# A change to a kernel

A Trainium2 kernel in Tile for eight cores. Each change is traced through the code before it is run; then its result is given, and at the end why.

## The inputs

From the reference program:

~~~python
kernel_name = 'mk_flamingo_gated_d1_seqx_r4_a90fb8'
~~~

The reference program's inputs, by name, type and shape, before any split over the cores:

~~~text
x: bfloat16 [2, 1024, 256]
ctx_1024: bfloat16 [2, 77, 256]
g_xattn: bfloat16 [1]
g_ffn: bfloat16 [1]
L0_xattn_Wq: bfloat16 [256, 256]
L0_xattn_bq: bfloat16 [256]
L0_xattn_Wk: bfloat16 [256, 256]
L0_xattn_bk: bfloat16 [256]
L0_xattn_Wv: bfloat16 [256, 256]
L0_xattn_bv: bfloat16 [256]
L0_xattn_Wo: bfloat16 [256, 256]
L0_xattn_bo: bfloat16 [256]
L0_ffn_Wg: bfloat16 [256, 8]
L0_ffn_W1: bfloat16 [8, 256, 512]
L0_ffn_W2: bfloat16 [8, 256, 512]
L0_ffn_W3: bfloat16 [8, 512, 256]
~~~

## The kernel

This version passes the check below. Lines that stand in the diff are not repeated here, as marked.

~~~python
# ... lines 1 to 230 stand in the diff
~~~

## The check

Each version is built for the chip and then run in the instruction-level simulator with its race detector on. The run must end, and the outputs must be finite and agree with the reference within bounds. A version can fail by a data race, a semaphore race, a deadlock, NaN or inf, wrong values, a read of memory that it has not written, or a refusal by the build. The simulator fills memory that was never written with NaN and refuses most reads of bytes that still belong to an earlier tile. Tile gives a tile its slot at its first write; tiles of one tag take their slots in the order in which the code first writes them, while other ready work may be reordered; a deadlock over slots is found when the kernel is built.

## Change 1, to the kernel above

~~~diff
--- before.py
+++ after.py
@@ -1,230 +1,482 @@
-import numpy as np
 import concourse.bass as bass
-from concourse import mybir
-F32, F16, BF = mybir.dt.float32, mybir.dt.float16, mybir.dt.bfloat16
+from concourse import dve_ops, mybir
+from concourse.libnrt import PhysicalAddress, get_dma_mask_from_physical, logical_to_physical_core_id
+from concourse.kernels.custom_comms.operand import DstId, remote_transfer
+F32, F16, BF, I32 = mybir.dt.float32, mybir.dt.float16, mybir.dt.bfloat16, mybir.dt.int32
 ACT = mybir.ActivationFunctionType
 ALU = mybir.AluOpType
 AX = mybir.AxisListType
+PE, AC, DV, PL = mybir.EngineType.PE, mybir.EngineType.Activation, mybir.EngineType.DVE, mybir.EngineType.Pool
 def input_shard_spec():
     return {
         "x": ("core_a", ("core_b", "hbm"), None),
         "ctx_1024": ("core_a", None, None),
     }
+def phys(lg, parity):
+    return logical_to_physical_core_id(lg, parity, trn_type="TRN2")
 def kernel(tc, ins, outs):
     nc = tc.nc
     out = outs[0]
     x, ctx = ins["x"], ins["ctx_1024"]
-    S = 77
+    S, SP = 77, 80
     I = lambda n: ins["L0_" + n]
     mm = nc.tensor.matmul
-    const = np.zeros((128, 128 + 8), np.float32)
-    const[:, :128] = np.eye(128)
-    for p in range(128):
-        const[p, 128 + p // 16] = 0.25
-    cdram = nc.inline_tensor(const, name="consts")
+    TK = [slice(0, 128), slice(128, 256)]
+    ENG = {PE, AC, DV, PL}
     with (
         tc.sbuf_pool(name="sb", bufs=1) as sb,
         tc.sbuf_pool(name="wk", bufs=2) as wk,
-        tc.psum_pool(name="ps", bufs=8) as psp,
+        tc.psum_pool(name="pa", bufs=1) as psa,
     ):
-        def bank(dt=F32, n=512):
-            return psp.tile([128, n], dt, tag="b", name="b")
-        x_sb = sb.tile([128, 2, 256], BF, name="x_sb")
-        ctx_sb = sb.tile([S, 256], BF, name="ctx_sb")
-        cst = sb.tile([128, 136], F32, name="cst")
-        Wk = sb.tile([128, 2, 256], BF, name="Wk_")
-        Wv = sb.tile([128, 2, 256], BF, name="Wv_")
-        Wq = sb.tile([128, 2, 256], BF, name="Wq_")
-        Wo = sb.tile([128, 2, 256], BF, name="Wo_")
-        Wg = sb.tile([128, 2, 8], BF, name="Wg_")
-        bqk = sb.tile([128, 2, 2], BF, name="bqk")
-        bvo = sb.tile([128, 2, 256], BF, name="bvo")
-        gts = sb.tile([128, 2], BF, name="gts")
-        W1 = sb.tile([128, 8, 2, 512], BF, name="W1_")
-        W2 = sb.tile([128, 8, 2, 512], BF, name="W2_")
-        W3 = sb.tile([128, 8, 4, 256], BF, name="W3_")
+        def T(shape, dt, name):
+            return sb.tile(shape, dt, name=name)
+        acc = psa.tile([128, 512], F32, name="acc")
+        py2 = [psa.tile([128, 2, 256], F32, name=f"py{i}") for i in range(2)]
+        x_sb, ctx_sb = T([128, 2, 256], BF, "x_sb"), T([S, 256], BF, "ctx_sb")
+        Wk, Wv, Wq, Wo = (T([128, 2, 256], BF, n) for n in ("Wk_", "Wv_", "Wq_", "Wo_"))
+        Wg = T([128, 2, 9], BF, "Wg_")
+        bqk, bvo, gts = T([4, 128], BF, "bqk"), T([128, 2, 256], BF, "bvo"), T([128, 2], BF, "gts")
+        W1, W2, W3 = T([128, 8, 2, 512], BF, "W1_"), T([128, 8, 2, 512], BF, "W2_"), T([128, 8, 4, 256], BF, "W3_")
+        idh, tri, ones, wz = (T([128, 128], F16, n) for n in ("idh", "tri", "ones", "wz"))
+        hm8, hm = T([128, 8], F16, "hm8"), T([128, 8, SP], F16, "hm")
+        ioti, iotr = T([128, 256], I32, "ioti"), T([128, 256], F16, "iotr")
+        iotpi, iotp = T([128, 4], I32, "iotpi"), T([128, 4], F32, "iotp")
+        epsc, zero8 = T([128, 1], F32, "epsc"), T([128, 8], F32, "zero8")
+        Va = T([S, 16, 17], F16, "Va")
+        st, mv, rs = T([128, 4, 6], F32, "st"), T([128, 4, 2], F32, "mv"), T([128, 4], F32, "rs")
+        xn, xnT, xTr = T([128, 2, 256], F16, "xn"), T([128, 2, 2, 128], F16, "xnT"), T([128, 2, 2, 128], BF, "xTr")
+        qT, cT = T([128, 2, 2, 128], F16, "qT"), T([128, 2, S], F16, "cT")
+        bqkT, kt, Kbd = T([128, 4], F32, "bqkT"), T([128, 2, SP], F16, "kt"), T([128, 2, 8, SP], F16, "Kbd")
+        nm_, PT = T([128, 2, 16], BF, "nm_"), T([S, 2, 16, 128], F16, "PT")
+        x1, yn, tg = T([128, 2, 256], F16, "x1"), T([128, 2, 256], F16, "yn"), T([128, 2], F32, "tg")
+        WoT, boT = T([128, 2, 256], BF, "WoT"), T([128, 2, 128], BF, "boT")
+        Phi, Plo, ncs, lgX = T([128, 2, 9], F16, "Phi"), T([128, 2, 9], F16, "Plo"), T([128, 8], F32, "ncs"), T([128, 2, 9], F32, "lgX")
+        l9, lgt, top = T([128, 2, 9], F32, "l9"), T([128, 2, 8], F32, "lgt"), T([128, 2, 8], F32, "top")
+        M, R1 = T([128, 2, 8], F16, "M"), T([128, 2, 8], F32, "R1")
+        cnti, basei, cum = T([1, 8], I32, "cnti"), T([1, 8], I32, "basei"), T([128, 8], F32, "cum")
+        G, gm, GA = T([128, 2, 8], F32, "G"), T([128, 2, 2], F32, "gm"), T([128, 2, 2], F16, "GA")
+        m1, th, hit = T([128, 2, 8], F32, "m1"), T([128, 2], F32, "th"), T([128, 2], F32, "hit")
+        wA, wAh = T([128, 2, 2], F32, "wA"), T([128, 2, 2], F16, "wAh")
+        gsb, wsb = T([128, 2, 256], F16, "gsb"), T([128, 2, 256], F16, "wsb")
+        ypk, ysb = T([128, 2, 768], BF, "ypk"), T([128, 4, 256], BF, "ysb")
+        mine = T([128, 2, 256], BF, "mine")
+        every = [T([128, 8, 256], BF, f"every{t}") for t in range(2)]
         kc = lambda w: w.rearrange("(c p) n -> p c n", p=128)
-        nc.sync.dma_start(out=x_sb[:], in_=x[0].rearrange("(p t) d -> p t d", t=2))
-        nc.scalar.dma_start(out=ctx_sb[:], in_=ctx[0])
-        nc.gpsimd.dma_start(out=cst[:], in_=cdram[:, :])
-        nc.scalar.dma_start(out=Wk[:], in_=kc(I("xattn_Wk")[:, :]))
-        nc.sync.dma_start(out=Wv[:], in_=kc(I("xattn_Wv")[:, :]))
-        nc.sync.dma_start(out=Wq[:], in_=kc(I("xattn_Wq")[:, :]))
-        nc.scalar.dma_start(out=gts[:, 0:1], in_=ins["g_xattn"][:].partition_broadcast(128))
-        nc.scalar.dma_start(out=gts[:, 1:2], in_=ins["g_ffn"][:].partition_broadcast(128))
-        nc.scalar.dma_start(out=bqk[:, 0, :], in_=I("xattn_bq")[:].rearrange("(c p) -> p c", p=128))
-        nc.scalar.dma_start(out=bqk[:, 1, :], in_=I("xattn_bk")[:].rearrange("(c p) -> p c", p=128))
-        nc.gpsimd.dma_start(out=bvo[:, 0, :], in_=I("xattn_bv")[:].partition_broadcast(128))
-        nc.gpsimd.dma_start(out=bvo[:, 1, :], in_=I("xattn_bo")[:].partition_broadcast(128))
-        nc.sync.dma_start(out=Wo[:], in_=kc(I("xattn_Wo")[:, :]))
-        nc.sync.dma_start(out=Wg[:], in_=kc(I("ffn_Wg")[:, :]))
-        for e in range(8):
-            nc.sync.dma_start(out=W1[:, e], in_=kc(I("ffn_W1")[e]))
-            nc.sync.dma_start(out=W2[:, e], in_=kc(I("ffn_W2")[e]))
-            nc.sync.dma_start(out=W3[:, e], in_=kc(I("ffn_W3")[e]))
-        tg = sb.tile([128, 2], F32, name="tg")
-        nc.scalar.activation(tg[:], gts[:], ACT.Tanh)
-        idh = sb.tile([128, 128], F16, name="idh")
-        nc.vector.tensor_copy(idh[:], cst[:, 0:128])
-        idb = sb.tile([128, 128], BF, name="idb")
-        nc.vector.tensor_copy(idb[:], cst[:, 0:128])
-        bqkf = sb.tile([128, 2, 2], F32, name="bqkf")
-        nc.vector.tensor_copy(bqkf[:], bqk[:])
-        epsc = sb.tile([128, 1], F32, name="epsc")
-        nc.vector.memset(epsc[:], 1e-5)
-        cT = sb.tile([128, 2, S], BF, name="cT")
-        for c in range(2):
-            p = bank(BF, 1024)
-            nc.tensor.transpose(p[:, 0:S], ctx_sb[:, c * 128:(c + 1) * 128], idb[:S, :S])
-            nc.vector.tensor_copy(cT[:, c, :], p[:, 0:S])
-        Kbd = sb.tile([128, 2, 8, S], F16, name="Kbd")
-        for m in range(2):
-            p = bank()
-            for c in range(2):
-                mm(p[:, 0:S], lhsT=Wk[:, c, m * 128:(m + 1) * 128], rhs=cT[:, c, :], start=c == 0, stop=c == 1)
-            kt = wk.tile([128, S], F32, name="kt")
-            nc.vector.tensor_scalar(kt[:], p[:, 0:S], bqkf[:, 1, m:m + 1], None, ALU.add)
-            nc.vector.tensor_tensor(
-                out=Kbd[:, m],
-                in0=kt[:].unsqueeze(1).to_broadcast([128, 8, S]),
-                in1=cst[:, 128:136].unsqueeze(2).to_broadcast([128, 8, S]),
-                op=ALU.mult)
-        Va = sb.tile([S, 16, 17], F16, name="Va")
-        nc.vector.memset(Va[:], 1.0)
-        p = bank()
-        for c in range(2):
-            mm(p[:S, 0:256], lhsT=cT[:, c, :], rhs=Wv[:, c, :], start=c == 0, stop=c == 1)
-        nc.vector.tensor_tensor(
-            out=Va[:, :, 0:16], in0=p[:S, 0:256].rearrange("p (h d) -> p h d", d=16),
-            in1=bvo[:S, 0, :].rearrange("p (h d) -> p h d", d=16), op=ALU.add)
-        def layernorm(src, dst, nm):
-            st = wk.tile([128, 2, 6], F32, name="st" + nm)
-            mv = wk.tile([128, 2, 2], F32, name="mv" + nm)
-            rs = wk.tile([128, 2], F32, name="rs" + nm)
-            for t in range(2):
-                nc.vector.bn_stats(st[:, t, :], src[:, t, :])
-                nc.vector.bn_aggr(mv[:, t, :], st[:, t, :])
-            nc.scalar.activation(rs[:], mv[:, :, 1], ACT.Ln, bias=epsc[:])
-            nc.scalar.activation(rs[:], rs[:], ACT.Exp, scale=-0.5)
-            for t in range(2):
-                nc.vector.tensor_scalar(dst[:, t, :], src[:, t, :], mv[:, t, 0:1], rs[:, t:t + 1], ALU.subtract, ALU.mult)
-        def transpose_tok(src, dst):
-            for t in range(2):
-                p = bank(F16, 1024)
-                for c in range(2):
-                    nc.tensor.transpose(p[:, c * 128:(c + 1) * 128], src[:, t, c * 128:(c + 1) * 128], idh[:])
-                nc.vector.tensor_copy(dst[:, :, t * 128:(t + 1) * 128], p[:, 0:256].rearrange("p (c n) -> p c n", c=2))
-        xn = sb.tile([128, 2, 256], F16, name="xn")
-        layernorm(x_sb, xn, "1")
-        xnT = sb.tile([128, 2, 256], F16, name="xnT")
-        transpose_tok(xn, xnT)
-        xr = sb.tile([128, 2, 256], F32, name="xr")
-        for t in range(2):
-            nc.vector.scalar_tensor_tensor(
-                out=xr[:, t, :], in0=bvo[:, 1, :], scalar=tg[:, 0:1], in1=x_sb[:, t, :], op0=ALU.mult, op1=ALU.add)
-        qT = sb.tile([128, 2, 256], F16, name="qT")
-        for m in range(2):
-            p = bank()
-            for c in range(2):
-                mm(p[:, 0:256], lhsT=Wq[:, c, m * 128:(m + 1) * 128], rhs=xnT[:, c, :], start=c == 0, stop=c == 1)
-            nc.vector.tensor_scalar(qT[:, m, :], p[:, 0:256], bqkf[:, 0, m:m + 1], None, ALU.add)
-        nm_ = sb.tile([128, 2, 16], BF, name="nm_")
-        x1 = sb.tile([128, 2, 256], F32, name="x1")
-        for t in range(2):
-            tk = slice(t * 128, (t + 1) * 128)
-            for g in range(4):
+        def evac(eng, dst, src):
+            if eng == "a":
+                nc.scalar.activation(dst, src, ACT.Identity)
+            else:
+                nc.vector.tensor_copy(dst, src)
+        with (
+            tc.psum_pool(name="ps", bufs=5) as psp,
+            tc.manual_schedule(engines=ENG),
+        ):
+            def bank():
+                return psp.tile([128, 512], F32, tag="b", name="b")
+            def dummies(n):
+                for _ in range(n):
+                    mm(acc[:, 0:128], lhsT=wz[:], rhs=wz[:], start=True, stop=True)
+            nc.sync.dma_start(out=x_sb[:], in_=x[0].rearrange("(t p) d -> p t d", t=2))
+            nc.scalar.dma_start(out=ctx_sb[:], in_=ctx[0])
+            nc.scalar.preload_act_table_set("natural_log_exp_and_others")
+            nc.sync.dma_start(out=Wk[:], in_=kc(I("xattn_Wk")[:, :]))
+            nc.sync.dma_start(out=Wq[:], in_=kc(I("xattn_Wq")[:, :]))
+            nc.gpsimd.dma_start(out=bqk[2:4, :], in_=I("xattn_bk")[:].rearrange("(c p) -> c p", p=128))
+            nc.gpsimd.dma_start(out=bqk[0:2, :], in_=I("xattn_bq")[:].rearrange("(c p) -> c p", p=128))
+            nc.sync.dma_start(out=Wo[:], in_=kc(I("xattn_Wo")[:, :]))
+            nc.sync.dma_start(out=Wv[:], in_=kc(I("xattn_Wv")[:, :]))
+            nc.sync.dma_start(out=Wg[:, :, 0:8], in_=kc(I("ffn_Wg")[:, :]))
+            for e in range(8):
+                nc.sync.dma_start(out=W1[:, e], in_=kc(I("ffn_W1")[e]))
+                nc.sync.dma_start(out=W2[:, e], in_=kc(I("ffn_W2")[e]))
+                nc.sync.dma_start(out=W3[:, e], in_=kc(I("ffn_W3")[e]))
+            nc.vector.memset(wz[:], 0.0)
+            nc.vector.memset(ones[:], 1.0)
+            nc.vector.memset(hm8[:], 0.25)
+            nc.vector.memset(epsc[:], 1e-5)
+            nc.vector.memset(zero8[:], 0.0)
+            nc.vector.memset(Wg[:, :, 8:9], 1.0 / 256)
+            nc.vector.memset(Va[:], 1.0)
+            for i in range(2):
+                nc.vector.memset(py2[i][:], 0.0)
+            nc.gpsimd.affine_select(out=idh[:], in_=ones[:], compare_op=ALU.is_equal, fill=0.0, base=0,
+                                    pattern=[[-1, 128]], channel_multiplier=1)
+            nc.gpsimd.affine_select(out=hm8[:], in_=hm8[:], compare_op=ALU.is_ge, fill=0.0, base=0,
+                                    pattern=[[-16, 8]], channel_multiplier=1)
+            nc.gpsimd.affine_select(out=hm8[:], in_=hm8[:], compare_op=ALU.is_ge, fill=0.0, base=15,
+                                    pattern=[[16, 8]], channel_multiplier=-1)
+            nc.gpsimd.dma_start(out=bvo[:, 1, :], in_=I("xattn_bo")[:].partition_broadcast(128))
+            nc.gpsimd.dma_start(out=bvo[:, 0, :], in_=I("xattn_bv")[:].partition_broadcast(128))
+            nc.gpsimd.dma_start(out=gts[:, 0:1], in_=ins["g_xattn"][:].partition_broadcast(128))
+            nc.gpsimd.dma_start(out=gts[:, 1:2], in_=ins["g_ffn"][:].partition_broadcast(128))
+            nc.gpsimd.affine_select(out=tri[:], in_=ones[:], compare_op=ALU.is_ge, fill=0.0, base=0,
+                                    pattern=[[1, 128]], channel_multiplier=-1)
+            nc.gpsimd.iota(ioti[:], pattern=[[1, 256]], base=1, channel_multiplier=0)
+            nc.gpsimd.iota(iotpi[:], pattern=[[128, 4]], base=1, channel_multiplier=1)
+            nc.gpsimd.tensor_copy(iotr[:], ioti[:])
+            nc.gpsimd.tensor_copy(iotp[:], iotpi[:])
+            nc.scalar.activation(hm[:], hm8[:].unsqueeze(2).to_broadcast([128, 8, SP]), ACT.Identity)
+            dummies(18)
+            def stats(i, src):
+                nc.vector.bn_stats(st[:, i, :], src)
+                nc.vector.bn_aggr(mv[:, i, :], st[:, i, :])
+            def rstd(i):
+                nc.scalar.activation(rs[:, i:i + 1], mv[:, i, 1:2], ACT.Ln, bias=epsc[:])
+                nc.scalar.activation(rs[:, i:i + 1], rs[:, i:i + 1], ACT.Exp, scale=-0.5)
+            def norm(i, src, dst):
+                nc.vector.tensor_scalar(dst, src, mv[:, i, 0:1], rs[:, i:i + 1], ALU.subtract, ALU.mult)
+            def transp(src):
+                p = bank()
+                for c in range(2):
+                    mm(p[:, c * 128:(c + 1) * 128], lhsT=src[:, c * 128:(c + 1) * 128], rhs=idh[:], start=True, stop=True)
+                return p
+            def Q_mm(t):
+                p = bank()
+                for m in range(2):
+                    for c in range(2):
+                        mm(p[:, m * 128:(m + 1) * 128], lhsT=Wq[:, c, m * 128:(m + 1) * 128], rhs=xnT[:, t, c, :], start=c == 0, stop=c == 1)
+                nc.scalar.activation(qT[:, t, 0, :], p[:, 0:128], ACT.Identity, bias=bqkT[:, 0:1])
+                nc.vector.tensor_scalar(qT[:, t, 1, :], p[:, 128:256], bqkT[:, 1:2], None, ALU.add)
+            def smax(t, g):
                 p = bank()
                 m, h0 = g // 2, (g % 2) * 4
-                mm(p[:, 0:4 * S], lhsT=qT[:, m, tk], rhs=Kbd[:, m, h0:h0 + 4, :].rearrange("p h k -> p (h k)"), start=True, stop=True)
+                mm(p[:, 0:4 * S].rearrange("p (h k) -> p h k", k=S), lhsT=qT[:, t, m, :], rhs=Kbd[:, m, h0:h0 + 4, 0:S], start=True, stop=True)
                 nc.vector.tensor_reduce(
                     nm_[:, t, 4 * g:4 * g + 4], p[:, 0:4 * S].rearrange("p (h k) -> p h k", k=S), AX.X, ALU.max, negate=True)
-        for t in range(2):
-            tk = slice(t * 128, (t + 1) * 128)
-            PT = wk.tile([S, 16, 128], F16, name="PT")
-            av = bank()
-            for g in range(4):
+            def probs(t, g):
                 p = bank()
                 m, h0 = g // 2, (g % 2) * 4
                 for j in range(4):
                     h = 4 * g + j
                     sl = slice(j * 128, (j + 1) * 128)
-                    mm(p[:S, sl], lhsT=Kbd[:, m, h0 + j, :], rhs=qT[:, m, tk], start=True, stop=False)
-                    mm(p[:S, sl], lhsT=nm_[:, t, h:h + 1].to_broadcast([128, S]), rhs=idb[:], start=False, stop=True)
-                nc.scalar.activation(PT[:, 4 * g:4 * g + 4, :].rearrange("p h k -> p (h k)"), p[:S, :], ACT.Exp)
+                    mm(p[:S, sl], lhsT=Kbd[:, m, h0 + j, 0:S], rhs=qT[:, t, m, :], start=True, stop=False)
+                    mm(p[:S, sl], lhsT=nm_[:, t, h:h + 1].to_broadcast([128, S]), rhs=idh[:], start=False, stop=True)
+                nc.scalar.activation(PT[:, t, 4 * g:4 * g + 4, :].rearrange("p h k -> p (h k)"), p[:S, :], ACT.Exp)
+            def av_mm(t, g, av):
                 for j in range(4):
                     h = 4 * g + j
-                    mm(av[:, h * 17:(h + 1) * 17], lhsT=PT[:, h, :], rhs=Va[:, h, :], start=True, stop=True)
-            av3 = av[:, 0:272].rearrange("p (h d) -> p h d", d=17)
-            rc = wk.tile([128, 16], F32, name="rc")
-            nc.vector.reciprocal(rc[:], av3[:, :, 16])
-            o = wk.tile([128, 256], F16, name="o")
-            nc.vector.tensor_tensor(out=o[:].rearrange("p (h d) -> p h d", d=16), in0=av3[:, :, 0:16],
-                                    in1=rc[:].unsqueeze(2).to_broadcast([128, 16, 16]), op=ALU.mult)
-            pt = bank(F16, 1024)
-            for c in range(2):
-                nc.tensor.transpose(pt[:, c * 128:(c + 1) * 128], o[:, c * 128:(c + 1) * 128], idh[:])
-            oT = wk.tile([128, 256], F16, name="oT")
-            nc.vector.tensor_copy(oT[:], pt[:, 0:256])
-            po = bank()
-            for c in range(2):
-                mm(po[:, 0:256], lhsT=oT[:, c * 128:(c + 1) * 128], rhs=Wo[:, c, :], start=c == 0, stop=c == 1)
-            nc.vector.scalar_tensor_tensor(out=x1[:, t, :], in0=po[:, 0:256], scalar=tg[:, 0:1], in1=xr[:, t, :],
-                                           op0=ALU.mult, op1=ALU.add)
-        yn = sb.tile([128, 2, 256], F16, name="yn")
-        layernorm(x1, yn, "2")
-        ynT = sb.tile([128, 2, 256], F16, name="ynT")
-        transpose_tok(yn, ynT)
-        lgt = sb.tile([128, 2, 8], F32, name="lgt")
-        w = sb.tile([128, 2, 8], F16, name="w")
-        for t in range(2):
+                    mm(av[:, h * 17:(h + 1) * 17], lhsT=PT[:, t, h, :], rhs=Va[:, h, :], start=True, stop=True)
+            def o_part(av):
+                av3 = av[:, 0:272].rearrange("p (h d) -> p h d", d=17)
+                rc = wk.tile([128, 16], F32, name="rc")
+                nc.vector.reciprocal(rc[:], av3[:, :, 16])
+                o = wk.tile([128, 256], F16, name="o")
+                nc.vector.tensor_tensor(out=o[:].rearrange("p (h d) -> p h d", d=16), in0=av3[:, :, 0:16],
+                                        in1=rc[:].unsqueeze(2).to_broadcast([128, 16, 16]), op=ALU.mult)
+                return o
+            def oT_part(o, eng):
+                p = transp(o)
+                oT = wk.tile([128, 256], F16, name="oT")
+                evac(eng, oT[:], p[:, 0:256])
+                return oT
+            def logits_mm(oT):
+                p = bank()
+                for c in range(2):
+                    mm(p[:, 0:9], lhsT=boT[:, c, :], rhs=Wg[:, c, :], start=c == 0, stop=False)
+                for c in range(2):
+                    for i, P in enumerate((Phi, Plo)):
+                        mm(p[:, 0:9], lhsT=oT[:, c * 128:(c + 1) * 128], rhs=P[:, c, :], start=False, stop=c == 1 and i == 1)
+                return p
+            def top2(t, p):
+                nc.vector.scalar_tensor_tensor(out=l9[:, t, :], in0=p[:, 0:9], scalar=tg[:, 0:1], in1=lgX[:, t, :], op0=ALU.mult, op1=ALU.add)
+                nc.vector.scalar_tensor_tensor(out=lgt[:, t, :], in0=ncs[:], scalar=l9[:, t, 8:9], in1=l9[:, t, 0:8], op0=ALU.mult, op1=ALU.add)
+                nc.vector.max(top[:, t, :], lgt[:, t, :])
+                nc.vector.tensor_scalar(M[:, t, :], lgt[:, t, :], top[:, t, 1:2], None, ALU.is_ge)
+            def x1_mm(oT):
+                p = bank()
+                mm(p[:, 0:256], lhsT=idh[:], rhs=bvo[:, 1, :], start=True, stop=False)
+                for c in range(2):
+                    mm(p[:, 0:256], lhsT=oT[:, c * 128:(c + 1) * 128], rhs=Wo[:, c, :], start=False, stop=c == 1)
+                return p
+            def x1_ev(t, p):
+                nc.vector.scalar_tensor_tensor(out=x1[:, t, :], in0=p[:, 0:256], scalar=tg[:, 0:1], in1=x_sb[:, t, :],
+                                               op0=ALU.mult, op1=ALU.add)
+            stats(0, x_sb[:, 0, :])
             p = bank()
             for c in range(2):
-                mm(p[:, 0:8], lhsT=ynT[:, c, t * 128:(t + 1) * 128], rhs=Wg[:, c, :], start=c == 0, stop=c == 1)
-            nc.vector.tensor_copy(lgt[:, t, :], p[:, 0:8])
-            top = wk.tile([128, 8], F32, name="top")
-            nc.vector.max(top[:], lgt[:, t, :])
-            d = wk.tile([128, 1], F32, name="d")
-            nc.vector.tensor_tensor(out=d[:], in0=top[:, 0:1], in1=top[:, 1:2], op=ALU.subtract)
-            th = wk.tile([128, 1], F32, name="th")
-            nc.scalar.activation(th[:], d[:], ACT.Tanh, scale=0.5)
-            p1 = wk.tile([128, 2], F32, name="p1")
-            nc.vector.tensor_scalar(p1[:, 0:1], th[:], 0.5, 0.5, ALU.mult, ALU.add)
-            nc.vector.tensor_scalar(p1[:, 1:2], th[:], -0.5, 0.5, ALU.mult, ALU.add)
-            ma = wk.tile([128, 8], F32, name="ma")
-            nc.vector.tensor_scalar(ma[:], lgt[:, t, :], top[:, 0:1], p1[:, 0:1], ALU.is_equal, ALU.mult)
-            mb = wk.tile([128, 8], F32, name="mb")
-            nc.vector.tensor_scalar(mb[:], lgt[:, t, :], top[:, 1:2], p1[:, 1:2], ALU.is_equal, ALU.mult)
-            nc.vector.tensor_tensor(out=w[:, t, :], in0=ma[:], in1=mb[:], op=ALU.add)
-        acc = bank()
-        for e in range(8):
-            wb = bank()
+                mm(p[:, c * S:(c + 1) * S], lhsT=ctx_sb[:, c * 128:(c + 1) * 128], rhs=idh[:S, :S], start=True, stop=True)
+            nc.vector.tensor_copy(cT[:].rearrange("p c n -> p (c n)"), p[:, 0:2 * S])
+            rstd(0)
+            stats(1, x_sb[:, 1, :])
+            rstd(1)
+            norm(0, x_sb[:, 0, :], xn[:, 0, :])
+            pxr = [transp(x_sb[:, t, :]) for t in range(2)]
+            evac("a", xTr[:, 0].rearrange("p c n -> p (c n)"), pxr[0][:, 0:256])
+            pk = bank()
+            for m in range(2):
+                for c in range(2):
+                    mm(pk[:, m * S:(m + 1) * S], lhsT=Wk[:, c, m * 128:(m + 1) * 128], rhs=cT[:, c, :], start=c == 0, stop=c == 1)
+            pb = bank()
+            mm(pb[:, 0:4], lhsT=bqk[:], rhs=idh[:4, :4], start=True, stop=True)
+            nc.vector.tensor_copy(bqkT[:], pb[:, 0:4])
+            for m in range(2):
+                nc.vector.tensor_scalar(kt[:, m, 0:S], pk[:, m * S:(m + 1) * S], bqkT[:, 2 + m:3 + m], None, ALU.add)
+                nc.vector.tensor_tensor(
+                    out=Kbd[:, m, :, 0:S],
+                    in0=kt[:, m, 0:S].unsqueeze(1).to_broadcast([128, 8, S]),
+                    in1=hm[:, :, 0:S], op=ALU.mult)
+                if m == 0:
+                    norm(1, x_sb[:, 1, :], xn[:, 1, :])
+            p = transp(xn[:, 0, :])
+            evac("a", xnT[:, 0].rearrange("p c n -> p (c n)"), p[:, 0:256])
+            dummies(4)
+            Q_mm(0)
+            p = transp(xn[:, 1, :])
+            evac("a", xnT[:, 1].rearrange("p c n -> p (c n)"), p[:, 0:256])
+            evac("a", xTr[:, 1].rearrange("p c n -> p (c n)"), pxr[1][:, 0:256])
+            pw = bank()
+            for c in range(2):
+                for a in range(2):
+                    mm(pw[:, c * 256 + a * 128:c * 256 + (a + 1) * 128], lhsT=Wo[:, a, c * 128:(c + 1) * 128], rhs=idh[:], start=True, stop=True)
+            smax(0, 0)
+            smax(0, 1)
+            Q_mm(1)
+            evac("a", WoT[:].rearrange("p c n -> p (c n)"), pw[:])
+            smax(0, 2)
+            probs(0, 0)
+            smax(0, 3)
+            pv_ = bank()
+            for c in range(2):
+                mm(pv_[:S, 0:256], lhsT=cT[:, c, :], rhs=Wv[:, c, :], start=c == 0, stop=False)
+            mm(pv_[:S, 0:256], lhsT=idh[:S, :S], rhs=bvo[:S, 0, :], start=False, stop=True)
+            probs(0, 1)
+            nc.scalar.activation(Va[:, :, 0:16], pv_[:S, 0:256].rearrange("p (h d) -> p h d", d=16), ACT.Identity)
+            smax(1, 0)
+            pr = bank()
+            for a in range(2):
+                for c in range(2):
+                    mm(pr[:, a * 9:(a + 1) * 9], lhsT=WoT[:, c, a * 128:(a + 1) * 128], rhs=Wg[:, c, :], start=c == 0, stop=c == 1)
             for t in range(2):
-                mm(wb[:, t * 128:(t + 1) * 128], lhsT=w[:, t, e:e + 1].to_broadcast([128, 128]), rhs=idh[:], start=True, stop=True)
-            xw = wk.tile([128, 2, 256], F16, name="xw")
-            nc.vector.tensor_tensor(out=xw[:], in0=ynT[:], in1=wb[:, 0:256].unsqueeze(1).to_broadcast([128, 2, 256]), op=ALU.mult)
-            hT = wk.tile([128, 4, 256], BF, name="hT")
-            for hh in range(2):
-                pu, pv = bank(), bank()
-                for j in range(2):
-                    hs = slice((2 * hh + j) * 128, (2 * hh + j + 1) * 128)
+                for c in range(2):
+                    mm(pr[:, 18 + t * 9:27 + t * 9], lhsT=xTr[:, t, c, :], rhs=Wg[:, c, :], start=c == 0, stop=c == 1)
+            for c in range(2):
+                mm(pr[:, 36:45], lhsT=ones[:], rhs=Wg[:, c, :], start=c == 0, stop=c == 1)
+            for c in range(2):
+                mm(pr[:, 64 + c * 128:192 + c * 128], lhsT=bvo[:, 1, c * 128:(c + 1) * 128], rhs=idh[:], start=True, stop=True)
+            probs(0, 2)
+            nc.scalar.activation(Phi[:].rearrange("p a n -> p (a n)"), pr[:, 0:18], ACT.Identity)
+            nc.scalar.activation(lgX[:].rearrange("p t n -> p (t n)"), pr[:, 18:36], ACT.Identity)
+            nc.scalar.activation(ncs[:], pr[:, 36:44], ACT.Identity, scale=-1.0)
+            smax(1, 1)
+            probs(0, 3)
+            smax(1, 2)
+            nc.vector.tensor_scalar(tg[:], gts[:], 30.0, None, ALU.min)
+            nc.scalar.activation(tg[:], tg[:], ACT.Exp, scale=2.0)
+            smax(1, 3)
+            nc.vector.tensor_scalar(tg[:], tg[:], 1.0, None, ALU.add)
+            nc.vector.tensor_tensor(out=Plo[:].rearrange("p a n -> p (a n)"), in0=pr[:, 0:18], in1=Phi[:].rearrange("p a n -> p (a n)"), op=ALU.subtract)
+            nc.vector.reciprocal(tg[:], tg[:])
+            nc.vector.tensor_copy(boT[:].rearrange("p a n -> p (a n)"), pr[:, 64:320])
+            nc.vector.tensor_scalar(tg[:], tg[:], -2.0, 1.0, ALU.mult, ALU.add)
+            av0 = bank()
+            probs(1, 0)
+            av_mm(0, 0, av0)
+            av_mm(0, 1, av0)
+            probs(1, 1)
+            av_mm(0, 2, av0)
+            av_mm(0, 3, av0)
+            probs(1, 2)
+            o0 = o_part(av0)
+            av1 = bank()
+            av_mm(1, 0, av1)
+            probs(1, 3)
+            oT0 = oT_part(o0, "v")
+            av_mm(1, 1, av1)
+            lg0 = logits_mm(oT0)
+            px0 = x1_mm(oT0)
+            av_mm(1, 2, av1)
+            top2(0, lg0)
+            x1_ev(0, px0)
+            av_mm(1, 3, av1)
+            o1 = o_part(av1)
+            oT1 = oT_part(o1, "a")
+            stats(2, x1[:, 0, :])
+            rstd(2)
+            prk = bank()
+            mm(prk[:, 0:8], lhsT=tri[:], rhs=M[:, 0, :], start=True, stop=True)
+            nc.vector.tensor_tensor(out=R1[:, 0, :], in0=prk[:, 0:8], in1=M[:, 0, :], op=ALU.mult)
+            lg1 = logits_mm(oT1)
+            px1 = x1_mm(oT1)
+            norm(2, x1[:, 0, :], yn[:, 0, :])
+            top2(1, lg1)
+            mm(prk[:, 8:16], lhsT=tri[:], rhs=M[:, 1, :], start=True, stop=False)
+            mm(prk[:, 8:16], lhsT=ones[:], rhs=M[:, 0, :], start=False, stop=True)
+            for t in range(2):
+                mm(prk[:, 16:24], lhsT=ones[:], rhs=M[:, t, :], start=t == 0, stop=t == 1)
+            x1_ev(1, px1)
+            stats(3, x1[:, 1, :])
+            rstd(3)
+            nc.vector.tensor_scalar(cnti[:], prk[0:1, 16:24], 1.0, None, ALU.max)
+            nc.vector.tensor_tensor(out=R1[:, 1, :], in0=prk[:, 8:16], in1=M[:, 1, :], op=ALU.mult)
+            nc.vector.tensor_copy(cum[:], prk[:, 16:24])
+        with (
+            tc.sbuf_pool(name="mk", bufs=2) as mk,
+            tc.psum_pool(name="pm", bufs=1) as pm,
+            tc.manual_schedule(engines=ENG),
+        ):
+            kr = {}
+            for eng, vals in ((nc.tensor, (1,)), (nc.scalar, (1, 2, 4, 256, 260)), (nc.vector, (1, 4, 256, 260))):
+                kr[eng] = {v: eng.to_reg(v) for v in vals}
+            _, n_e = nc.values_load_multi_w_load_instructions(
+                cnti[0:1, 0:8], engines=[PE, AC, DV], min_val=1, max_val=256,
+                skip_runtime_bounds_check_because="a sum of a 0/1 mask over 256 tokens, at least 1")
+            def pat(eng, n, step, num):
+                k = kr[eng]
+                return [(k[1], n), (k[step] if step else 0, k[num]), (0, k[1]), (0, k[1])]
+            def shapes(e):
+                q = 3 * (e % 3)
+                rp = nc.tensor.shape_register(q)
+                nc.tensor.move_shape([rp], [pat(nc.tensor, n_e[e], 0, 1)])
+                ra = [nc.scalar.shape_register(q + i) for i in range(3)]
+                nc.scalar.move_shape(ra, [pat(nc.scalar, n_e[e], 256, 4), pat(nc.scalar, n_e[e], 260, 4), pat(nc.scalar, n_e[e], 256, 2)])
+                rd = [nc.vector.shape_register(q + i) for i in range(2)]
+                nc.vector.move_shape(rd, [pat(nc.vector, n_e[e], 256, 4), pat(nc.vector, n_e[e], 260, 4)])
+                return rp, ra, rd
+            def perm(e):
+                t_ = mk.tile([128, 2, 256], BF, name="perm", bufs=4)
+                for t in range(2):
+                    nc.vector.tensor_scalar(t_[:, t, :], iotr[:], R1[:, t, e:e + 1], None, ALU.is_equal)
+                return t_
+            def gather(e):
+                p = pm.tile([128, 2, 256], F32, tag="xg", name="pxg")
+                rp, ra, _ = R[e]
+                for c in range(2):
+                    for t in range(2):
+                        mm(p[:, c, :].shape_from_register(rp), lhsT=yn[:, t, c * 128:(c + 1) * 128],
+                           rhs=perms[e][:, t, :].shape_from_register(rp), start=t == 0, stop=t == 1)
+                g = mk.tile([128, 2, 256], BF, name="xg", bufs=3)
+                nc.scalar.activation(g[:].shape_from_register(ra[2]), p[:].shape_from_register(ra[2]), ACT.Identity)
+                return g
+            def up(W, e, g, tag):
+                p = pm.tile([128, 4, 256], F32, tag=tag, name="p" + tag)
+                rp = R[e][0]
+                for j in range(4):
                     for c in range(2):
-                        mm(pu[:, j * 256:(j + 1) * 256], lhsT=W1[:, e, c, hs], rhs=ynT[:, c, :], start=c == 0, stop=c == 1)
+                        mm(p[:, j, :].shape_from_register(rp), lhsT=W[:, e, c, j * 128:(j + 1) * 128],
+                           rhs=g[:, c, :].shape_from_register(rp), start=c == 0, stop=c == 1)
+                return p
+            def bcast(src, dst):
+                for k in range(2):
+                    for t in range(2):
+                        mm(acc[:, k * 256 + t * 128:k * 256 + (t + 1) * 128], lhsT=src[:, t, k:k + 1].to_broadcast([128, 128]),
+                           rhs=idh[:], start=True, stop=True)
+                nc.scalar.activation(dst[:].rearrange("p k n -> p (k n)"), acc[:], ACT.Identity)
+            def slots():
+                nc.vector.tensor_tensor_scan(G[:, 0, :], cum[:], zero8[:], 0.0, ALU.add, ALU.add)
+                nc.vector.tensor_tensor(out=cum[:], in0=G[:, 0, :], in1=cum[:], op=ALU.subtract)
+                nc.vector.tensor_scalar(basei[:], cum[0:1, :], 512.0, None, ALU.min)
+                nc.vector.tensor_tensor(out=G[:], in0=M[:], in1=cum[:].unsqueeze(1).to_broadcast([128, 2, 8]), op=ALU.mult)
+                nc.vector.tensor_tensor(out=G[:], in0=G[:], in1=R1[:], op=ALU.add)
+                nc.vector.tensor_reduce(gm[:, :, 0], G[:], AX.X, ALU.max)
+                nc.vector.tensor_reduce(gm[:, :, 1], G[:], AX.X, ALU.add)
+                nc.vector.tensor_tensor(out=gm[:, :, 1], in0=gm[:, :, 1], in1=gm[:, :, 0], op=ALU.subtract)
+                nc.vector.tensor_copy(GA[:], gm[:])
+            def diff(t):
+                nc.vector.scalar_tensor_tensor(out=th[:, t:t + 1], in0=top[:, t, 0:1], scalar=top[:, t, 1:2], in1=rs[:, 2 + t:3 + t],
+                                               op0=ALU.subtract, op1=ALU.mult)
+            def weights():
+                for t in range(2):
+                    nc.vector.tensor_scalar(m1[:, t, :], lgt[:, t, :], top[:, t, 0:1], None, ALU.is_equal)
+                for t in range(2):
+                    nc.vector.scalar_tensor_tensor(out=G[:, t, :], in0=G[:, t, :], scalar=gm[:, t, 0:1], in1=m1[:, t, :],
+                                                   op0=ALU.is_equal, op1=ALU.mult, accum_out=hit[:, t:t + 1])
+                nc.vector.tensor_scalar(hit[:], hit[:], -0.5, None, ALU.add)
+                nc.vector.tensor_tensor(out=hit[:], in0=hit[:], in1=th[:], op=ALU.mult)
+                nc.vector.tensor_scalar(wAh[:, :, 0], hit[:], 0.5, None, ALU.add)
+                nc.vector.tensor_scalar(wAh[:, :, 1], hit[:], -1.0, 0.5, ALU.mult, ALU.add)
+            ohs = {}
+            def onehot(b):
+                ab = []
+                for k, eng in enumerate((nc.vector, nc.vector)):
+                    o_ = mk.tile([128, 256], F16, name=f"oh{k}")
+                    eng.scalar_tensor_tensor(out=o_[:], in0=gsb[:, k, :], scalar=iotp[:, b:b + 1], in1=wsb[:, k, :],
+                                             op0=ALU.is_equal, op1=ALU.mult)
+                    ab.append(o_)
+                oh = ohs[b] = mk.tile([128, 256], F16, name="oh", bufs=4)
+                nc.gpsimd.tensor_tensor(out=oh[:], in0=ab[0][:], in1=ab[1][:], op=ALU.add)
+            R, xgs, hs, perms = {}, {}, {}, {}
+            perms[0] = perm(0)
+            norm(3, x1[:, 1, :], yn[:, 1, :])
+            R[0] = shapes(0)
+            xgs[0] = gather(0)
+            perms[1] = perm(1)
+            R[1] = shapes(1)
+            xgs[1] = gather(1)
+            slots()
+            for t in range(2):
+                diff(t)
+            _, base = nc.values_load_multi_w_load_instructions(
+                basei[0:1, 0:8], engines=[AC], min_val=0, max_val=512,
+                skip_runtime_bounds_check_because="clamped to 512")
+            perms[2] = perm(2)
+            for e in range(9):
+                if e < 8:
+                    rp, ra, rd = R[e]
+                    pu = up(W1, e, xgs[e], "u")
+                    su = mk.tile([128, 4, 260], BF, name="su")
+                    nc.scalar.activation(su[:, :, 0:256].shape_from_register(ra[1]), pu[:].shape_from_register(ra[0]), ACT.Silu)
+                    pv = up(W2, e, xgs[e], "v")
+                    if e + 2 < 8:
+                        R[e + 2] = shapes(e + 2)
+                        xgs[e + 2] = gather(e + 2)
+                    h = hs[e] = mk.tile([128, 4, 256], BF, name="hT")
+                    nc.vector.custom_op(dve_ops.TENSOR_TENSOR_REDUCE, out=h[:].shape_from_register(rd[0]),
+                                        in0=pv[:].shape_from_register(rd[0]), in1=su[:, :, 0:256].shape_from_register(rd[1]), s1=1.0)
+                    if e + 3 < 8:
+                        perms[e + 3] = perm(e + 3)
+                if e == 0:
+                    nc.scalar.activation(th[:], th[:], ACT.Tanh, scale=0.5)
+                    weights()
+                if e >= 1:
+                    f = e - 1
+                    py = py2[f % 2]
+                    rf = R[f][0]
                     for c in range(2):
-                        mm(pv[:, j * 256:(j + 1) * 256], lhsT=W2[:, e, c, hs], rhs=xw[:, c, :], start=c == 0, stop=c == 1)
-                su = wk.tile([128, 512], BF, name="su")
-                nc.scalar.activation(su[:], pu[:], ACT.Silu)
-                nc.vector.tensor_tensor(out=hT[:, 2 * hh:2 * hh + 2, :].rearrange("p j n -> p (j n)"), in0=su[:], in1=pv[:], op=ALU.mult)
+                        for j in range(4):
+                            mm(py[:, c, :].shape_from_register(rf), lhsT=W3[:, f, j, c * 128:(c + 1) * 128],
+                               rhs=hs[f][:, j, :].shape_from_register(rf), start=j == 0, stop=j == 3)
+                    nc.scalar.activation(ypk[:, :, bass.ds(base[f], 256)], py[:], ACT.Identity)
+                if e == 1:
+                    bcast(GA, gsb)
+                if e == 2:
+                    bcast(wAh, wsb)
+                if 3 <= e < 7:
+                    onehot(e - 3)
+            pt = [pm.tile([128, 4, 256], F32, tag="u", name="pt0")[:, 0, :], pm.tile([128, 4, 256], F32, tag="v", name="pt1")[:, 0, :],
+                  pm.tile([128, 2, 256], F32, tag="xg", name="pt2")[:, 0, :], py2[0][:, 0, :]]
+            for b in range(4):
+                for c in range(2):
+                    mm(pt[b][:, c * 128:(c + 1) * 128], lhsT=ypk[:, c, b * 128:(b + 1) * 128], rhs=idh[:], start=True, stop=True)
+                evac("av"[b % 2], ysb[:, b, :], pt[b])
             for t in range(2):
-                for j in range(4):
-                    mm(acc[:, t * 256:(t + 1) * 256], lhsT=hT[:, j, t * 128:(t + 1) * 128], rhs=W3[:, e, j, :],
-                       start=(e == 0 and j == 0 and t == 0), stop=(e == 7 and j == 3), skip_group_check=True)
-        mine = sb.tile([128, 512], BF, name="mine")
-        every = sb.tile([128, 8, 512], BF, name="every")
-        nc.vector.scalar_tensor_tensor(out=mine[:], in0=acc[:], scalar=tg[:, 1:2], in1=x1[:].rearrange("p t d -> p (t d)"),
-                                       op0=ALU.mult, op1=ALU.add)
-        with tc.collective(replica_groups=[list(range(8))], shared_outs=[every[:]], sems=1) as cc:
-            (recv,) = cc.sems
-            cc.remote_dma_broadcast_einops(every[:], mine[:], remote_sem=recv, repeat="R p f -> S p R f")
-            cc.wait_inc(recv, 16, acquire=[every[:]])
-        flat = out.rearrange("b s d -> (b s) d").rearrange("(r p t) d -> p r (t d)", r=8, t=2)
-        nc.sync.dma_start(out=flat, in_=every[:])
+                for b in range(4):
+                    mm(acc[:, t * 256:(t + 1) * 256], lhsT=ohs[b][:, TK[t]], rhs=ysb[:, b, :],
+                       start=b == 0 and t == 0, stop=b == 3, skip_group_check=True)
+            flat = out.rearrange("b s d -> (b s) d").rearrange("(r t p) d -> t p r d", r=8, t=2)
+            with tc.collective(replica_groups=[list(range(8))], shared_outs=[e[:] for e in every], sems=2) as cc:
+                for t in range(2):
+                    nc.vector.scalar_tensor_tensor(out=mine[:, t, :], in0=acc[:, t * 256:(t + 1) * 256], scalar=tg[:, 1:2],
+                                                   in1=x1[:, t, :], op0=ALU.mult, op1=ALU.add)
+                for arm in tc.SwitchCoreId([PL, mybir.EngineType.SP, AC], n=512):
+                    rank = arm.logical % 8
+                    lead = arm.logical - rank
+                    me, dst = arm.pa.phys, phys(lead, arm.node_id_4)
+                    if rank != 0:
+                        pa = PhysicalAddress.from_phys(dst)
+                        for t in range(2):
+                            cc.remote_dma_fused([remote_transfer(
+                                dst_ids=[DstId(rid=pa.rid, pnc=pa.pnc)],
+                                dma_engine_mask=get_dma_mask_from_physical(me, dst),
+                                remote_sem=cc.sems[t].sem,
+                                src=mine[:, t, :],
+                                dst=every[t][:, rank, :])])
+                    else:
+                        cc.wait_entry_barrier(synchronizes=[])
+                        for t in range(2):
+                            tot = sum(bin(get_dma_mask_from_physical(phys(lead + r, arm.node_id_4), me)).count("1")
+                                      for r in range(1, 8))
+                            cc.wait_inc(cc.sems[t], tot, acquire=[every[t][:]])
+                        for t in range(2):
+                            nc.scalar.dma_start(out=flat[t, :, 0, :], in_=mine[:, t, :])
+                        for t in range(2):
+                            nc.sync.dma_start(out=flat[t, :, 1:8, :], in_=every[t][:, 1:8, :])
~~~

### Trace

1. Hunks in order.
   - Imports and helpers: `DstId`, `remote_transfer`, `phys`. No buffer is touched.
   - Pools: `pa` holds `acc` and `py2`; `ps` has 5 banks and is later replaced by `pm`; `wk` and `sb` are reworked.
   - Phase 1 (`manual_schedule`): loads, masks, LayerNorm, Q/K/V, softmax, `o`, `logits_mm`, `top2`, ranks `R1`, counts `cnti`.
   - Phase 2: counts go to registers, then `shapes`, `perm`, `gather`, `up`, `W3` matmuls, `ypk` packing, and `onehot` scatter into `acc`.
   - Output: `mine` goes to `every[t]` on core 0 by `remote_dma_fused`, with two semaphores, then to DRAM.

2. PSUM space. `acc` takes 1 bank and `py2` takes 2 (128×2×256 fp32 is 2 KiB per partition). With `ps` the total is 3+5 = 8. In phase 2 the tags "u" and "v" take 4 KiB, 2 banks each, and "xg" takes 1, so 3+5 = 8 again. This fits the eight banks that the Trainium skill's PSUM page gives.

3. Can the 5 slots of tag "b" lock up? `pxr[1]` is written early and read only after the evacuation of `transp(xn[:, 1, :])`. Between them come `pk`, `pb`, `transp(xn0)`, `Q_mm(0)` and `transp(xn1)`. Slots come from the free pool. By then the slots of the `cT` source, `pxr[0]` and `pk` have been read out by earlier instructions, so a slot is free while `pxr[1]` is held. Later, `prk`, `lg1`, `px1` and two more at most are live. No cycle appears.

4. Accumulation bits. In `pr` and `prk` each group finishes before the next `start=True` in that bank. In the final `acc`, only `b == 0 and t == 0` has `start`, so it clears the whole bank; t=1 at columns 256:512 finds clear bits and overwrites. This closes on the PSUM page's rule that `first_mm` clears bits over the bank.

5. Routing arithmetic. `Wg[:, :, 8:9]` is 1/256, so column 8 gives the mean of x1. `ncs` is minus the column sum, and `lgt` is the centred logits. `diff` restores the rstd factor. `tri` gives inclusive ranks 1..n, and `iotr` starts at 1, so `perm` selects slot rank−1. The algebra is consistent.

6. Full reads of `py`. `nc.scalar.activation(ypk[:, :, bass.ds(base[f], 256)], py[:], ...)` reads all 256 columns, while the matmuls write only a register's count. `nc.vector.memset(py2[i][:], 0.0)` covers the rest. Later experts overwrite the tail, and `base[7]+256` is at least 512 when the counts sum to 512. Closed by that memset.

7. Shape registers. `q = 3 * (e % 3)` gives bases 0, 3, 6, 0, 3, 6, 0, 3. On PE the single register `rp` is number q. Before the loop, `R[0]` has q=0 and `R[1]` has q=3.
   - Trip e=0: `up(W1,0)` uses register 0, then `shapes(2)` writes register 6. There is no W3 work.
   - Trip e=1: `up` uses register 3. Then `R[e + 2] = shapes(e + 2)` is `shapes(3)`, q=0, and `nc.tensor.move_shape([rp], ...)` puts `n_e[3]` into PE register 0. Later in the same trip f=0, `rf = R[f][0]` is PE register 0.
   - Is register 0 still holding `n_e[0]` there? PE is in `ENG`, so the written order holds, and `move_shape` precedes the W3 matmuls. No line restores the value.

8. The general case: at trip e, `shapes(e+2)` uses (e+2)%3, and f=e−1 uses (e−1)%3. These are equal. The clash therefore occurs at e = 1, 2, 3, 4, 5, that is f = 0..4 running with `n_e[f+3]`. A middle trip, e=3: `shapes(5)` has q=6, and f=2 also has q=6. At e=6, 7 and 8 there is no new `shapes`, so f=5, 6, 7 keep their own counts.

9. Do the other engines' registers suffer the same? The ACT registers `ra[0]`, `ra[1]` of expert e are used before `shapes(e+2)`, and `rd` of e lies in another residue. Only `rf` reaches back to e−1.

10. Consequence for `rhs=hs[f][:, j, :].shape_from_register(rf)`. `hs[0]` is written by `TENSOR_TENSOR_REDUCE` with `rd[0]`, pattern (1, n_e[0]), (256, 4), so columns n_e[0]..255 of each j are not written by anyone.
    - If `n_e[3] > n_e[0]`, say 70 against 60, columns 60..69 are read without ever having been written in that tile; `mk` has two "hT" slots and f=0 and f=1 are their first users.
    - From f=2 the slot's tail holds bytes of the tile two experts earlier, and such a read is refused.
    - If `n_e[f+3] < n_e[f]`, the last columns of `py` keep zero or stale data instead of expert f's rows, and that part of `ypk` is wrong but finite.

11. Which happens? The counts are runtime values averaging 64 per expert (512/8), on eight cores with different tokens and five pairs each. For every pair on every core to satisfy `n_e[f+3] <= n_e[f]` would be unusual, so an over-long read is very likely to come up. NaN from f=0 would land in `ypk` columns that f=1 overwrites, so the read itself, rather than the output, is the likelier place of detection.

12. The remaining places. `every[t][:, 1:8, :]` is written by ranks 1..7 and waited for with `cc.wait_inc(cc.sems[t], tot, ...)`; rank 0's own share goes from `mine` directly. `ohs` has 4 buffers for 4 blocks. `perm` has 4 buffers, with at most e..e+3 live. Nothing further is found there.

13. Forecast. The certain fault is the overwritten PE shape register: W3 matmuls of experts 0..4 run with another expert's column count. An excess count reads `hT` bytes that were never written or belong to an earlier tile, and it is met before any output comparison. A deficit gives wrong values only at the end. The read fault should therefore come first, with NaN on the way as the nearest alternative.

Verdict before the run: it reads memory that it has not written, or goes out of bounds (chance of passing: 5 in 100).

### Result

The version read memory that it had not written, or went out of bounds.

~~~text
concourse.bass_interp.WorkerFailure: Worker process crashed during simulation: 1 (exit code 1), 2 (exit code 1), 3 (exit code 1), 4 (exit code 1), 5 (exit code 1), 6 (exit code 1), 7 (exit code 1), 8 (exit code 1)
Worker 1 raised RuntimeError: Attempt to read data for sbuf tensor hT_738 (id: 93) accessed memory that's partially uninitialized
(The other workers' errors are in this exception's `raised`, and on stderr.)
~~~

## Trying a fix

Steps 7 and 8 found it. Worker 1's `hT_738`, partially uninitialized, is an `hT` tile read by the W3 matmuls through `rf`, whose PE register `shapes(e + 2)` has overwritten. Experts e-1 to e+2 need four PE numbers; `e % 4` supplies them.

~~~diff
--- before.py
+++ after.py
@@ -326,5 +326,5 @@
             def shapes(e):
                 q = 3 * (e % 3)
-                rp = nc.tensor.shape_register(q)
+                rp = nc.tensor.shape_register(e % 4)
                 nc.tensor.move_shape([rp], [pat(nc.tensor, n_e[e], 0, 1)])
                 ra = [nc.scalar.shape_register(q + i) for i in range(3)]
~~~

Trip e now rewrites PE register (e+2) % 4 while f=e-1 reads (e-1) % 4, so every W3 read has the width that `rd[0]` wrote. PE uses numbers 0 to 3, inside the range 0 to 8 already used on ACT; no memory is added. The risk is a second fault hidden until now, in the final scatter or the sends to rank 0, which may not have been reached. Chance of passing: 77 in 100.

The patched version passed the check.

The pass confirms that the overwritten PE register was the fault, and that the scatter and the sends to rank 0 hide no second one in this run; the patched version was not run on a chip. It cures the fault, adds no wait and changes no order; it takes only a fourth PE register number. ACT and DVE keep `q = 3 * (e % 3)`, and the code shows no delayed use of theirs that would need mending.

## Why change 1 failed

The rule comes from the code: a shape register holds only its last `move_shape`, and an access takes the count held when its engine reaches it in the written order. Before the change no count was held in a register: each W3 matmul read fixed columns of an `hT` that was written whole.

A chip would be harmed too, by the code: where `n_e[f+3]` is smaller, the last rows of expert f never reach `py` and stale or zero values are packed. The extra columns of the opposite case land in `ypk` columns that the next expert overwrites.

The trace in hindsight. Steps 7 and 8 decided it, and step 9 rightly confined the clash to `rf`, since a change on PE alone was enough. Step 10 gave the kind of read that was refused. The recount agrees: e+2 < 8 ends at e = 5, and 512/8 is 64. Step 3's "two more at most" and step 11's likelihood were estimates; the result settles that an over-long read does occur, and the pass of the patched version supports steps 2 and 3. Which expert the refused tile belongs to is not printed; f = 0 or 1, the first users of the two slots, is likely.

To carry over. When a pipelined loop rotates a fixed set of shape registers, count the experts whose registers are live from the earliest prefetch to the last delayed use (here e−1 to e+2, four) and compare that with the rotation modulus, in the written order of the trip.
